# A change to a kernel

A Trainium2 kernel in raw Bass. Each change is traced through the code before it is run; then its result is given, and at the end why.

## The inputs

From the reference program:

~~~python
kernel_name = 'mk_xattn_ffn_d1_seqx_r8_6e47cb'
~~~

The reference program's inputs, by name, type and shape:

~~~text
x: float32 [4, 256, 128]
ctx_1024: float32 [4, 512, 128]
L0_xattn_cos: float32 [512, 32]
L0_xattn_sin: float32 [512, 32]
L0_xattn_ln_lat_g: float32 [128]
L0_xattn_ln_lat_b: float32 [128]
L0_xattn_ln_ctx_g: float32 [128]
L0_xattn_ln_ctx_b: float32 [128]
L0_xattn_Wq: float32 [128, 1024]
L0_xattn_Wkv: float32 [128, 2048]
L0_xattn_Wo: float32 [1024, 128]
L0_xattn_bo: float32 [128]
L0_ffn_gamma1: float32 [128]
L0_ffn_Wq: float32 [128, 128]
L0_ffn_bq: float32 [128]
L0_ffn_Wdown: float32 [128, 64]
L0_ffn_bdown: float32 [64]
L0_ffn_Wup: float32 [64, 256]
L0_ffn_bup: float32 [256]
L0_ffn_Wo: float32 [128, 128]
L0_ffn_bo: float32 [128]
L0_ffn_gamma2: float32 [128]
L0_ffn_Wg: float32 [128, 8]
L0_ffn_bg: float32 [8]
L0_ffn_We: float32 [8, 128, 128]
~~~

## The kernel

This version passes the check below. Parts that the changes do not touch are left out, as marked.

~~~python
import concourse.bass as bass
from concourse import mybir
from contextlib import ExitStack
fp32 = mybir.dt.float32
fp32r = mybir.dt.float32r
ALU = mybir.AluOpType
ACT = mybir.ActivationFunctionType
AX = mybir.AxisListType.X
NB = 4
NT = 256
NS = 512
D = 128
H = 16
DH = 64
HALF = DH // 2
INNER = H * DH
PAIRS = H // 2
NPAIR = NB * PAIRS
TT = NT // 128
SC = NS // 128
LN_EPS = 1e-5
RMS_EPS = 1e-6
# ... lines 23 to 28 left out
NE = 8
SCALE2 = GD ** -0.5
KV_AHEAD = 2
# ... lines 32 to 39 stand in the diff
def side_step(slot, pos):
    for b in range(NB):
        name = POST_STEPS.get((slot - PAIRS * (b + 1), pos))
        if name:
            return name, b
        name = PREP_STEPS.get((slot - PAIRS * (b - 1), pos)) if b else None
# ... lines 46 to 58 stand in the diff
    if p >= PAIRS - 2 and b + 1 < NB:
        first = 8 * (b + 1) + 2 * (p - (PAIRS - 2))
# ... lines 61 to 66 left out
def xattn_ffn(nc, x, ctx, cos, sin, ln_lat_g, ln_lat_b, ln_ctx_g, ln_ctx_b, Wq, Wkv, Wo, bo,
              gamma1, f_Wq, f_bq, f_Wdown, f_bdown, f_Wup, f_bup, f_Wo, f_bo, gamma2, f_Wg, f_bg, f_We, out):
    es = ExitStack()
    with es:
        def sb(name, shape, dt=fp32):
            return es.enter_context(nc.sbuf_tensor(name, shape, dt))
        def pb(name):
            return es.enter_context(nc.psum_tensor(name, [128, 512], fp32))
        def sem(name):
            return es.enter_context(nc.semaphore(name))
        x_in = sb("x_in", [128, NB * TT, D])
# ... lines 78 to 83 left out
        trig4 = prod[:, 1, INNER:2 * INNER].rearrange("p (w c r i) -> p w c r i", w=2, c=SC, r=4)
# ... lines 85 to 87 left out
        CTX_G, CTX_B, LAT_G, LAT_B, GAM1, GAM2 = (vec[:, i:i + 1] for i in range(6))
# ... lines 89 to 92 left out
        fbup_r = sb("fbup_r", [128, 2 * D])
        fbg_r = sb("fbg_r", [128, NE])
# ... lines 95 to 110 left out
        c_rstd = sb("c_rstd", [128, SC])
        ctx_n = sb("ctx_n", [128, SC, D])
# ... lines 113 to 121 stand in the diff
        ctxT = sb("ctxT", [128, 2, NS], fp32r)
        latT = sb("latT", [128, 2, NT], fp32r)
# ... lines 124 to 130 left out
        esum = sb("esum", [128, 4, 2, NT])
        u = sb("u", [128, PAIRS, NT])
        spread_f = u[:, :, 0:128]
        on = sb("on", [128, PAIRS, NT])
        moe = on[:, :, :].rearrange("p g n -> p (g n)").rearrange("p (t e d) -> p t e d", t=TT, e=NE)
        rec = sb("rec", [128, NT])
        recS = sb("recS", [128, 2, NT], fp32r)
        f_stat = sb("f_stat", [128, TT, 6])
# ... lines 139 to 151 stand in the diff
        att = sb("att", [128, TT, G, G])
        amax = sb("amax", [128, TT, G])
        aden = sb("aden", [128, TT, G])
        o2 = sb("o2", [128, TT, D])
        h2T = sb("h2T", [128, NT])
# ... lines 157 to 159 left out
        gate = sb("gate", [128, TT, NE])
        half_p = sb("half_p", [128, SC])
        sc_bank = [pb(f"sc{i}") for i in range(3)]
        pj_a = pb("pj_a")
# ... lines 164 to 170 stand in the diff
        s_const = sem("s_const")
# ... lines 172 to 182 left out
        s_lstat = sem("s_lstat")
        s_lrstd = sem("s_lrstd")
# ... lines 185 to 192 stand in the diff
        s_khi = sem("s_khi")
# ... lines 194 to 196 left out
        s_qlo = sem("s_qlo")
        s_vproj = sem("s_vproj")
        s_v = sem("s_v")
        s_score = sem("s_score")
        s_exp = sem("s_exp")
        s_clip = sem("s_clip")
        s_esum = sem("s_esum")
# ... lines 204 to 208 left out
        s_xb = sem("s_xb")
# ... lines 210 to 217 stand in the diff
        s_prod = sem("s_prod")
# ... lines 219 to 224 left out
        s_ss2 = sem("s_ss2")
# ... lines 226 to 231 stand in the diff
        s_moe = sem("s_moe")
        s_y = sem("s_y")
# ... lines 234 to 236 left out
        own_pool = sem("own_pool")
# ... lines 238 to 243 stand in the diff
            ctx_v = ctx.rearrange("b (c p) d -> p (b c) d", p=128)
            out_v = out.rearrange("b (t p) d -> b p t d", p=128)
            def load_ctx(b):
                if b >= 2:
                    sp.wait_ge(s_ctxn, b - 1)
                sp.dma_start(ctx_in[:, b % 2, :, :], ctx_v[:, SC * b:SC * b + SC, :]).then_inc(ld_ctx[b], 16)
            load_ctx(0)
            sp.dma_start(wk_in, Wkv[:, 0:INNER]).then_inc(ld["wk"], 16)
            sp.dma_start(x_in[:, :, :], x_v).then_inc(ld["x"], 16)
# ... lines 253 to 255 left out
            sp.dma_start(wv_in, Wkv[:, INNER:2 * INNER]).then_inc(ld["wv"], 16)
            load_ctx(1)
            sp.dma_start(wo[:, :, :], Wo.rearrange("(g p) n -> p g n", p=128)).then_inc(ld["wo"], 16)
            for dst, src in ((fwq[:, :], f_Wq), (fwdown[:, :], f_Wdown), (fwup[:, :], f_Wup), (fwo[:, :], f_Wo),
                             (fwg[:, :], f_Wg), (fwe[:, :, :], f_We.rearrange("e d f -> d e f"))):
                sp.dma_start(dst, src).then_inc(ld["ffn"], 16)
            sp.dma_start(bdown_c[:, :], f_bdown.rearrange("(p a) -> p a", a=1)).then_inc(ld["bias"], 16)
            for dst, row in ((bo_r, bo), (fbo_r, f_bo), (fbq_r, f_bq), (fbup_r, f_bup), (fbg_r, f_bg)):
                sp.dma_start(dst[:, :], row.rearrange("(a n) -> a n", a=1).to_broadcast([128, row.shape[0]]))\
                    .then_inc(ld["bias"], 16)
# ... lines 266 to 272 stand in the diff
        def _(pe):
# ... lines 274 to 328 left out
            def times_values(j):
                b, p = divmod(j, PAIRS)
                pe.wait_ge(s_clip, 2 * j + 2)
                pe.wait_ge(s_v, 8 * b + (4 if p < PAIRS // 2 else 8))
                if j:
                    pe.wait_ge(s_u, j)
                for c in range(SC):
                    for h in range(2):
                        col = 128 * p + DH * h
                        last = nc.tensor.matmul(pv_bank[DH * h:DH * h + DH, 0:NT], v[:, c, col:col + DH],
                                                e[:, (2 * j + h) % 4, c, :], start=(c == 0), stop=(c == SC - 1))
# ... lines 340 to 377 stand in the diff
                    if name == "norm0" and b == 0:
                        pe.wait_ge(s_spread, 1)
                    for i in range(2):
                        p = 2 * int(name[4]) + i
                        dst = side[:, i * NT:(i + 1) * NT]
                        nc.tensor.matmul(dst, spread[:, p, :], recS[:, 0, :], start=True, stop=False)
                        last = nc.tensor.matmul(dst, spread[:, p, :], recS[:, 1, :], start=False, stop=True)
                elif name == "out_proj":
                    if b == 0:
                        pe.wait_ge(ld["wo"], 16)
                    for t in range(TT):
                        for p in range(PAIRS):
                            last = nc.tensor.matmul(side[:, t * D:(t + 1) * D], on[:, p, 128 * t:128 * t + 128],
# ... lines 391 to 397 stand in the diff
                    for t in range(TT):
                        nc.tensor.matmul(side[:, t * D:(t + 1) * D], hT[:, 128 * t:128 * t + 128], fwq[:, :],
                                         start=True, stop=True)
                    last = nc.tensor.matmul(side[0:L, NT:2 * NT], fwdown[:, :], hT[:, :], start=True, stop=True)
                elif name == "keyval2":
                    for t in range(TT):
                        last = nc.tensor.matmul(side[:, 2 * D * t:2 * D * (t + 1)], dT[:, 128 * t:128 * t + 128],
# ... lines 405 to 418 stand in the diff
                                                start=True, stop=True)
                elif name.startswith("moe"):
# ... lines 421 to 427 stand in the diff
                    side_product(*step)
            for name, b in FIRST_STEPS:
# ... lines 430 to 449 left out
        def _(act):
            def own(ins):
                own.n += 1
                ins.then_inc(own_act, 1)
                act.wait_ge(own_act, own.n)
# ... lines 455 to 471 left out
            def value_copy(n):
# ... lines 473 to 477 left out
                nc.scalar.activation(v[:, c, 512 * half:512 * half + 512], pj_b[:, :], ACT.Copy).then_inc(s_v, 1)
            def exps(j, h):
                for half in range(2):
                    n = 4 * j + 2 * h + half
                    act.wait_ge(s_score, n + 1)
                    if j >= 2 and h == 0 and half == 0:
                        act.wait_ge(s_pv, j - 1)
                        act.wait_ge(s_esum, 2 * (j - 1))
                    nc.scalar.activation(e[:, (2 * j + h) % 4, 2 * half:2 * half + 2, :].rearrange("p c n -> p (c n)"),
                                         sc_bank[n % 3][:, :], ACT.Exp, scale=SCALE).then_inc(s_exp, 1)
# ... lines 488 to 553 stand in the diff
                take(name, b)
            act.wait_ge(ld["wq"], 16)
            wq_twice = wq_in.rearrange("k (h d) -> k h d", h=H)
            for t in range(2):
                nc.scalar.activation(wqD[:, 0, :, t, :], wq_twice, ACT.Copy).then_inc(s_wqhi, 1)
            take(*FIRST_STEPS[3])
            act.wait_ge(ld["wv"], 16)
            nc.scalar.activation(wvS[:, 0, :], wv_in, ACT.Copy).then_inc(s_wvhi, 1)
            def second_layer(slot):
                for b in range(NB):
                    r = slot - PAIRS * (b + 1)
                    if r in (5, 6):
                        t = r - 5
                        act.wait_ge(s_attm, TT * b + t + 1)
                        a = att[:, t, :, :].rearrange("p h g -> p (h g)")
# ... lines 569 to 575 stand in the diff
            for slot in range(-KV_AHEAD, LAST_SLOT):
                if 0 <= slot < NPAIR:
# ... lines 578 to 600 left out
        def weighted_values(engine, t, hh):
            v_v = kv2[:, t, :].rearrange("p (g c) -> p c g", g=G)[:, GD:2 * GD, :]
            return engine.tensor_tensor(
                prod[:, t, 1024 * hh:1024 * hh + 1024].rearrange("p (h d g) -> p h d g", h=G // 2, d=GD),
                att[:, t, 8 * hh:8 * hh + 8, :].unsqueeze(2).to_broadcast([128, G // 2, GD, G]),
                v_v.unsqueeze(1).to_broadcast([128, G // 2, GD, G]), ALU.mult)
        @block.vector
        def _(dve):
            def own(ins):
                own.n += 1
                ins.then_inc(own_dve, 1)
                dve.wait_ge(own_dve, own.n)
# ... lines 613 to 615 left out
            def statistics(mv, stat, tiles):
                for t, tile in enumerate(tiles):
                    last = nc.vector.bn_stats(stat[:, t, :], tile)
                own(last)
                for t in range(len(tiles)):
                    last = nc.vector.bn_aggr(mv[:, t, :], stat[:, t, :])
                return last
            def normalise(dst, src, mv, rstd, n):
                for t in range(n):
                    last = nc.vector.tensor_scalar(dst[:, t, :], src[:, t, :], mv[:, t, 0:1], rstd[:, t:t + 1],
                                                   ALU.subtract, ALU.mult)
                return last
            def ctx_statistics(b):
                dve.wait_ge(ld_ctx[b], 16)
                statistics(c_mv, c_stat, [ctx_in[:, b % 2, c, :] for c in range(SC)]).then_inc(s_cstat, 1)
# ... lines 631 to 667 stand in the diff
                    dve.wait_ge(s_kproj, 2 * j + i + 1)
                    nc.vector.tensor_tensor(dst[:, j % 2, :], bank[:, :], trig[:, :], ALU.mult).then_inc(s_kmul, 1)
# ... lines 670 to 690 left out
            def tokens(b):
                return x_in[:, TT * b:TT * b + TT, :]
            def side_taken(slot, pos):
                step = side_step(slot, pos)
# ... lines 695 to 698 left out
            def twice(row):
# ... lines 700 to 753 stand in the diff
                                            ALU.subtract).then_inc(s_glm, 1)
            def gates(b):
# ... lines 756 to 758 left out
                nc.vector.tensor_tensor(gate[:, :, :], gl[:, :, :], gden[:, :].unsqueeze(2).to_broadcast([128, TT, NE]),
                                        ALU.mult).then_inc(s_gate, 1)
# ... lines 761 to 773 left out
            def reduce_outputs(b, t):
                o_t = o2[:, t, :].rearrange("p (h d) -> p h d", h=G)
                for hh in range(2):
                    pr = prod[:, t, 1024 * hh:1024 * hh + 1024].rearrange("p (h d g) -> p h d g", h=G // 2, d=GD)
                    last = nc.vector.tensor_reduce(o_t[:, 8 * hh:8 * hh + 8, :], pr, AX, ALU.add)
                own(last)
# ... lines 780 to 800 stand in the diff
                    if (r, when) == (0, "late"):
# ... lines 802 to 811 stand in the diff
                        own(last)
                    if (r, when) == (4, "late"):
                        reduce_logits(b, 0)
# ... lines 815 to 835 stand in the diff
                nc.vector.tensor_copy(trig4[:, 0, :, r, :], cos_in[:, :, :]).then_inc(s_trig, 1)
            for r in range(4):
                nc.vector.tensor_scalar(trig4[:, 1, :, r, :], sin_in[:, :, :], -1.0 if r % 2 == 0 else 1.0,
                                        None, ALU.mult).then_inc(s_trig, 1)
# ... lines 840 to 844 left out
            for s in range(2):
                src = f(wkA[:, s, :]).rearrange("k (h t i) -> k h t i", t=2, i=HALF)
                dst = wkB[:, s, :].rearrange("k (h t i) -> k h t i", t=2, i=HALF)
# ... lines 848 to 855 stand in the diff
            split_latT(0)
            for slot in range(-KV_AHEAD, LAST_SLOT):
# ... lines 858 to 882 left out
                if more:
                    if p == 1:
                        ctx_statistics(b + 1)
# ... lines 886 to 894 stand in the diff
        def _(pool):
            def own(ins):
                own.n += 1
                ins.then_inc(own_pool, 1)
                pool.wait_ge(own_pool, own.n)
            own.n = 0
            def inverse_root(dst, var, eps):
                own(nc.gpsimd.tensor_scalar_add(dst, var, eps))
                return nc.gpsimd.tensor_tensor(dst, dst, half_p[:, 0:dst.shape[1]], ALU.pow)
# ... lines 904 to 913 stand in the diff
            nc.gpsimd.memset(half_p[:, :], -0.5)
            own(nc.gpsimd.memset(ident[:, :], 0.0))
# ... lines 916 to 923 stand in the diff
            pool.wait_ge(s_wvhi, 1)
# ... lines 925 to 938 left out
            def chunk_sums(j, h):
                n = 2 * j + h
                pool.wait_ge(s_clip, n + 1)
                if j >= 2 and h == 0:
                    pool.wait_ge(s_sum, j // 2)
# ... lines 944 to 950 stand in the diff
                    n //= 2
                    own(nc.gpsimd.tensor_tensor(moe[:, t, 0:n, :], moe[:, t, 0:n, :], moe[:, t, n:2 * n, :], ALU.add))
                nc.gpsimd.tensor_tensor(x_in[:, TT * b + t, :], x_in[:, TT * b + t, :], moe[:, t, 0, :], ALU.add)\
                    .then_inc(s_y, 1)
            def second_layer(slot, part):
                for b in range(NB):
                    r = slot - PAIRS * (b + 1)
                    if (r, part) == (1, 0):
                        if b == 0:
                            pool.wait_ge(ld["bias"], 16 * 6)
                        pool.wait_ge(s_latn, b + 1)
                        tokens = x_in[:, TT * b:TT * b + TT, :]
                        nc.gpsimd.tensor_tensor(tokens, tokens, bo_r[:, :].unsqueeze(1).to_broadcast([128, TT, D]),
# ... lines 964 to 1017 stand in the diff
        'L0_ffn_Wo', 'L0_ffn_bo', 'L0_ffn_gamma2', 'L0_ffn_Wg', 'L0_ffn_bg', 'L0_ffn_We']
_OUTS = [((4, 256, 128), 'float32')]
def kernel(**inputs):
# ... lines 1021 to 1026 left out
    for name in _INS:
        a = _np.ascontiguousarray(inputs[name])
        arrays[f"in_{name}_dram"] = a
        args.append(nc.dram_tensor(f"in_{name}_dram", a.shape, _mybir.dt.from_np(a.dtype), kind="ExternalInput").ap())
    for i, (shape, dtype) in enumerate(_OUTS):
        dt = _mybir.dt.from_np(_np.dtype(dtype))
        args.append(nc.dram_tensor(f"out_{i}_dram", shape, dt, kind="ExternalOutput").ap())
# ... lines 1034 to 1037 left out
~~~

## The check

Each version is built for the chip and then run in the instruction-level simulator with its race detector on. The run must end, and the outputs must be finite and agree with the reference within bounds. A version can fail by a data race, a semaphore race, a deadlock, NaN or inf, wrong values, a read of memory that it has not written, or a refusal by the build. The simulator fills memory that was never written with NaN and refuses most reads of bytes that still belong to an earlier tile.

## Change 1, to the kernel above

~~~diff
--- before.py
+++ after.py
@@ -32,8 +32,8 @@
 LAST_SLOT = NPAIR + 2 * PAIRS
 POST_STEPS = {
     (0, "c"): "norm0", (1, "a"): "norm1", (1, "b"): "norm2", (1, "c"): "norm3", (2, "a"): "out_proj",
-    (2, "c"): "h_T", (3, "a"): "query_down", (3, "c"): "keyval2", (10, "b"): "o_T", (11, "b"): "out_proj2",
-    (12, "a"): "h2_T", (12, "c"): "gate", (13, "a"): "moe0", (13, "c"): "moe1", (14, "a"): "moe2", (14, "b"): "moe3",
+    (2, "c"): "h_T", (3, "a"): "query_down", (3, "c"): "keyval2", (8, "a"): "o_T", (8, "b"): "out_proj2",
+    (10, "b"): "h2_T", (11, "b"): "gate", (12, "a"): "moe0", (12, "c"): "moe1", (13, "a"): "moe2", (13, "c"): "moe3",
 }
 PREP_STEPS = {(4, "b"): "ctx_T", (5, "b"): "lat_T"}
 FIRST_STEPS = [("ctx_T", 0), ("cos_T", 0), ("sin_T", 0), ("lat_T", 0)]
@@ -46,13 +46,26 @@
         if name:
             return name, b
     return None
+TAIL_BANKS = {
+    ("moe1", NB - 2): 1, ("moe3", NB - 2): 1,
+    ("norm0", NB - 1): 1, ("norm1", NB - 1): 2, ("norm2", NB - 1): 3, ("norm3", NB - 1): 4, ("out_proj", NB - 1): 5,
+    ("h_T", NB - 1): 2, ("query_down", NB - 1): 3, ("keyval2", NB - 1): 4, ("o_T", NB - 1): 2,
+    ("out_proj2", NB - 1): 3, ("h2_T", NB - 1): 4, ("gate", NB - 1): 5,
+    ("moe0", NB - 1): 0, ("moe1", NB - 1): 1, ("moe2", NB - 1): 2, ("moe3", NB - 1): 3,
+}
+SIDE_BANKS = 6
 def side_order():
-    order = list(FIRST_STEPS)
+    steps = list(FIRST_STEPS)
     for slot in range(-KV_AHEAD, LAST_SLOT):
         for pos in "abc":
             if side_step(slot, pos):
-                order.append(side_step(slot, pos))
-    return {step: n for n, step in enumerate(order)}
+                steps.append(side_step(slot, pos))
+    order, used = {}, [0] * SIDE_BANKS
+    for step in steps:
+        k = TAIL_BANKS.get(step, 0)
+        order[step] = (k, used[k])
+        used[k] += 1
+    return order
 SIDE = side_order()
 def value_units(slot):
     b, p = divmod(slot, PAIRS)
@@ -113,9 +126,7 @@
         l_stat = sb("l_stat", [128, TT, 6])
         l_mv = sb("l_mv", [128, TT, 2])
         l_rstd = sb("l_rstd", [128, TT])
-        l2_mv = sb("l2_mv", [128, TT, 2])
         l2_rstd = sb("l2_rstd", [128, TT])
-        lat_1 = sb("lat_1", [128, TT, D])
         lat_2 = sb("lat_2", [128, TT, D])
         ctxT_f = sb("ctxT_f", [128, NS])
         latT_f = sb("latT_f", [128, NT])
@@ -139,13 +150,13 @@
         f_mv = sb("f_mv", [128, TT, 2])
         f_rstd = sb("f_rstd", [128, TT])
         xl = sb("xl", [128, 2, TT, D])
-        ss1 = sb("ss1", [128, TT])
         rr1 = sb("rr1", [128, TT])
         ss2 = sb("ss2", [128, TT])
         rr2 = sb("rr2", [128, TT])
         hn = sb("hn", [128, TT, D])
         hT = sb("hT", [128, NT])
         oT = sb("oT", [128, NT])
+        hn2 = sb("hn2", [128, TT, D])
         q2 = sb("q2", [128, TT, D])
         dT = sb("dT", [L, NT])
         kv2 = sb("kv2", [128, TT, 2 * D])
@@ -164,7 +175,7 @@
         pj_b = pb("pj_b")
         pv_bank = pb("pv")
         sum_bank = pb("sums")
-        side = pb("side")
+        side_banks = [pb("side")] + sc_bank + [pj_a, pj_b]
         ld = {n: sem(f"ld_{n}") for n in ("wk", "trig", "x", "wv", "wq", "bias", "wo", "ffn")}
         ld_ctx = [sem(f"ld_ctx{b}") for b in range(NB)]
         ld_vec = [sem(f"ld_vec{i}") for i in range(6)]
@@ -185,8 +196,8 @@
         s_latn = sem("s_latn")
         s_ctxT = sem("s_ctxT")
         s_latT = sem("s_latT")
-        s_side = sem("s_side")
-        s_side_free = sem("s_side_free")
+        s_side = [sem(f"s_side{k}") for k in range(SIDE_BANKS)]
+        s_side_free = [sem(f"s_side_free{k}") for k in range(SIDE_BANKS)]
         s_kproj = sem("s_kproj")
         s_kmul = sem("s_kmul")
         s_krot = sem("s_krot")
@@ -210,8 +221,6 @@
         s_fstat = sem("s_fstat")
         s_frstd = sem("s_frstd")
         s_xl = sem("s_xl")
-        s_ss1 = sem("s_ss1")
-        s_rr1 = sem("s_rr1")
         s_hn = sem("s_hn")
         s_xlb = sem("s_xlb")
         s_q2 = sem("s_q2")
@@ -226,6 +235,7 @@
         s_rr2 = sem("s_rr2")
         s_hn2 = sem("s_hn2")
         s_x23 = sem("s_x23")
+        s_mix = sem("s_mix")
         s_glm = sem("s_glm")
         s_gle = sem("s_gle")
         s_gate = sem("s_gate")
@@ -238,6 +248,12 @@
         def f(ap):
             return ap.bitcast(fp32)
         block = es.enter_context(nc.Block())
+        def made(name, b):
+            k, n = SIDE[name, b]
+            return s_side[k], n + 1
+        def taken(name, b):
+            k, n = SIDE[name, b]
+            return s_side_free[k], n + 1
         @block.sync
         def _(sp):
             x_v = x.rearrange("b (t p) d -> p (b t) d", p=128)
@@ -266,7 +282,10 @@
             for b in range(2, NB):
                 load_ctx(b)
             for b in range(NB):
-                sp.wait_ge(s_y, TT * (b + 1))
+                if b < NB - 1:
+                    sp.wait_ge(s_y, TT * (b + 1))
+                else:
+                    sp.wait_ge(s_mix, TT * NE)
                 sp.dma_start(out_v[b], x_in[:, TT * b:TT * b + TT, :]).then_inc(s_out, 16)
             sp.wait_ge(s_out, 16 * NB)
         @block.tensor
@@ -340,38 +359,55 @@
                 last.then_inc(s_pv, 1)
             def sums(j):
                 b, p = divmod(j, PAIRS)
-                pe.wait_ge(s_esum, 2 * j + 2)
+                if j < NPAIR - 1:
+                    pe.wait_ge(s_esum, 2 * j + 2)
+                    source, chunks = esum, 2
+                else:
+                    pe.wait_ge(s_clip, 2 * j + 2)
+                    source, chunks = e, SC
                 if p == 1 and b:
                     pe.wait_ge(s_rec, b)
                 if j == 1:
                     pe.wait_ge(s_const, 2)
                 w = sum_rows[:, 24 - 8 * (p // 2):56 - 8 * (p // 2)]
-                for c in range(2):
+                for c in range(chunks):
                     for g in range(4):
                         last = nc.tensor.matmul(sum_bank[32 * g:32 * g + 32, 0:NT], w,
-                                                esum[:, (2 * (j - 1) + g) % 4, c, :],
-                                                start=(p == 1 and c == 0), stop=(p == PAIRS - 1 and c == 1))
+                                                source[:, (2 * (j - 1) + g) % 4, c, :],
+                                                start=(p == 1 and c == 0), stop=(p == PAIRS - 1 and c == chunks - 1))
                 last.then_inc(s_sum, 1)
-            def transposes(tiles):
+            def transposes(side, tiles):
                 for t, tile in enumerate(tiles):
                     last = nc.tensor.transpose(side[:, 128 * t:128 * t + 128], tile, ident[:, :])
                 return last
             def side_product(name, b):
-                n = SIDE[name, b]
+                k, n = SIDE[name, b]
+                side = side_banks[k]
+                source = {"out_proj": "norm3", "query_down": "h_T", "keyval2": "query_down", "out_proj2": "o_T",
+                          "gate": "h2_T"}.get(name)
+                if source:
+                    pe.wait_ge(*taken(source, b))
                 if n:
-                    pe.wait_ge(s_side_free, n)
+                    pe.wait_ge(s_side_free[k], n)
+                elif 1 <= k <= 3:
+                    pe.wait_ge(s_exp, 4 * NPAIR)
+                elif k == 4:
+                    pe.wait_ge(s_qlo, NPAIR)
+                elif k == 5:
+                    pe.wait_ge(s_kmul, 2 * NPAIR)
+                    pe.wait_ge(s_v, 8 * NB)
                 if name == "ctx_T":
                     if b == 0:
                         pe.wait_ge(s_const, 1)
                     pe.wait_ge(s_ctxn, b + 1)
-                    last = transposes([ctx_n[:, c, :] for c in range(SC)])
+                    last = transposes(side, [ctx_n[:, c, :] for c in range(SC)])
                 elif name in ("cos_T", "sin_T"):
                     which = int(name == "sin_T")
                     pe.wait_ge(s_trig, 4 * (which + 1))
-                    last = transposes([trig4[:, which, c, :, :].rearrange("p r i -> p (r i)") for c in range(SC)])
+                    last = transposes(side, [trig4[:, which, c, :, :].rearrange("p r i -> p (r i)") for c in range(SC)])
                 elif name == "lat_T":
                     pe.wait_ge(s_latn, b + 1)
-                    last = transposes([lat_2[:, t, :] for t in range(TT)])
+                    last = transposes(side, [lat_2[:, t, :] for t in range(TT)])
                 elif name.startswith("norm"):
                     if name == "norm0":
                         pe.wait_ge(s_recS, b + 1)
@@ -391,7 +427,7 @@
                                                     wo[:, p, :], start=(p == 0), stop=(p == PAIRS - 1))
                 elif name == "h_T":
                     pe.wait_ge(s_hn, b + 1)
-                    last = transposes([hn[:, t, :] for t in range(TT)])
+                    last = transposes(side, [hn[:, t, :] for t in range(TT)])
                 elif name == "query_down":
                     if b == 0:
                         pe.wait_ge(ld["ffn"], 16 * 6)
@@ -405,14 +441,14 @@
                                                 fwup[:, :], start=True, stop=True)
                 elif name == "o_T":
                     pe.wait_ge(s_o2, b + 1)
-                    last = transposes([o2[:, t, :] for t in range(TT)])
+                    last = transposes(side, [o2[:, t, :] for t in range(TT)])
                 elif name == "out_proj2":
                     for t in range(TT):
                         last = nc.tensor.matmul(side[:, t * D:(t + 1) * D], oT[:, 128 * t:128 * t + 128], fwo[:, :],
                                                 start=True, stop=True)
                 elif name == "h2_T":
                     pe.wait_ge(s_hn2, b + 1)
-                    last = transposes([hn[:, t, :] for t in range(TT)])
+                    last = transposes(side, [hn2[:, t, :] for t in range(TT)])
                 elif name == "gate":
                     for t in range(TT):
                         last = nc.tensor.matmul(side[:, t * NE:(t + 1) * NE], h2T[:, 128 * t:128 * t + 128], fwg[:, :],
@@ -421,7 +457,7 @@
                     t, half = divmod(int(name[3]), 2)
                     w = fwe[:, 4 * half:4 * half + 4, :].rearrange("d e f -> d (e f)")
                     last = nc.tensor.matmul(side[:, :], h2T[:, 128 * t:128 * t + 128], w, start=True, stop=True)
-                last.then_inc(s_side, 1)
+                last.then_inc(s_side[k], 1)
             def side_at(slot, pos):
                 step = side_step(slot, pos)
                 if step:
@@ -488,66 +524,67 @@
             def attention_copy(j):
                 act.wait_ge(s_pv, j + 1)
                 if j >= PAIRS:
-                    act.wait_ge(s_side_free, SIDE[f"norm{j % PAIRS // 2}", j // PAIRS - 1] + 1)
+                    act.wait_ge(*taken(f"norm{j % PAIRS // 2}", j // PAIRS - 1))
                 nc.scalar.activation(u[:, j % PAIRS, :], pv_bank[:, 0:NT], ACT.Copy).then_inc(s_u, 1)
             def side_taken(slot, pos):
                 step = side_step(slot, pos)
                 if step:
                     take(*step)
             def take(name, b):
-                full = SIDE[name, b] + 1
+                k = SIDE[name, b][0]
+                side, free = side_banks[k], s_side_free[k]
                 if name == "ctx_T":
-                    act.wait_ge(s_side, full)
+                    act.wait_ge(*made(name, b))
                     if b == 0:
                         act.wait_ge(ld_vec[0], 16)
                         act.wait_ge(ld_vec[1], 16)
                     else:
                         act.wait_ge(s_ctxT, b)
                     nc.scalar.activation(ctxT_f[:, :], side[:, :], ACT.Identity, scale=CTX_G, bias=CTX_B)\
-                        .then_inc(s_side_free, 1)
+                        .then_inc(free, 1)
                 elif name in ("cos_T", "sin_T"):
-                    act.wait_ge(s_side, full)
+                    act.wait_ge(*made(name, b))
                     dst = cosT if name == "cos_T" else sinT
-                    nc.scalar.activation(dst[:, :], side[:, :], ACT.Copy).then_inc(s_side_free, 1)
+                    nc.scalar.activation(dst[:, :], side[:, :], ACT.Copy).then_inc(free, 1)
                 elif name == "lat_T":
-                    act.wait_ge(s_side, full)
+                    act.wait_ge(*made(name, b))
                     if b == 0:
                         act.wait_ge(ld_vec[2], 16)
                         act.wait_ge(ld_vec[3], 16)
                     else:
                         act.wait_ge(s_latT, b)
                     nc.scalar.activation(latT_f[:, :], side[:, 0:NT], ACT.Identity, scale=LAT_G, bias=LAT_B)\
-                        .then_inc(s_side_free, 1)
+                        .then_inc(free, 1)
                 elif name == "h_T":
                     if b == 0:
                         act.wait_ge(ld_vec[4], 16)
-                    act.wait_ge(s_side, full)
-                    nc.scalar.activation(hT[:, :], side[:, 0:NT], ACT.Copy, scale=GAM1).then_inc(s_side_free, 1)
+                    act.wait_ge(*made(name, b))
+                    nc.scalar.activation(hT[:, :], side[:, 0:NT], ACT.Copy, scale=GAM1).then_inc(free, 1)
                 elif name == "query_down":
                     if b == 0:
                         act.wait_ge(ld["bias"], 16 * 6)
                     act.wait_ge(s_q2, b + 1)
                     nc.scalar.activation(dT[:, :], side[0:L, NT:2 * NT], ACT.Identity, bias=bdown_c[:, :])\
-                        .then_inc(s_side_free, 1)
+                        .then_inc(free, 1)
                 elif name == "o_T":
-                    act.wait_ge(s_side, full)
-                    nc.scalar.activation(oT[:, :], side[:, 0:NT], ACT.Copy).then_inc(s_side_free, 1)
+                    act.wait_ge(*made(name, b))
+                    nc.scalar.activation(oT[:, :], side[:, 0:NT], ACT.Copy).then_inc(free, 1)
                 elif name == "h2_T":
                     if b == 0:
                         act.wait_ge(ld_vec[5], 16)
-                    act.wait_ge(s_side, full)
-                    nc.scalar.activation(h2T[:, :], side[:, 0:NT], ACT.Copy, scale=GAM2).then_inc(s_side_free, 1)
-                elif name.startswith("moe"):
+                    act.wait_ge(*made(name, b))
+                    nc.scalar.activation(h2T[:, :], side[:, 0:NT], ACT.Copy, scale=GAM2).then_inc(free, 1)
+                elif name.startswith("moe") and b < NB - 1:
                     t, half = divmod(int(name[3]), 2)
                     if name == "moe0":
                         act.wait_ge(s_gate, b + 1)
                     if half == 0 and b:
                         act.wait_ge(s_y, TT * (b - 1) + t + 1)
-                    act.wait_ge(s_side, full)
+                    act.wait_ge(*made(name, b))
                     for i in range(4):
                         last = nc.scalar.activation(moe[:, t, 4 * half + i, :], side[:, D * i:D * i + D], ACT.Copy,
                                                     scale=gate[:, t, 4 * half + i:4 * half + i + 1])
-                        last.then_inc(s_side_free if i == 3 else s_moe, 1)
+                        last.then_inc(free if i == 3 else s_moe, 1)
             act.wait_ge(ld["wk"], 16)
             nc.scalar.activation(wkA[:, 0, :], wk_in, ACT.Copy).then_inc(s_wkhi, 1)
             for name, b in FIRST_STEPS[:3]:
@@ -569,7 +606,7 @@
                         nc.scalar.activation(a, a, ACT.Exp, scale=SCALE2).then_inc(s_atte, 1)
             def gate_exps(slot):
                 for b in range(NB):
-                    if slot - PAIRS * (b + 1) == 12:
+                    if slot - PAIRS * (b + 1) == 11:
                         act.wait_ge(s_glm, b + 1)
                         a = gl[:, :, :].rearrange("p t n -> p (t n)")
                         nc.scalar.activation(a, a, ACT.Exp).then_inc(s_gle, 1)
@@ -631,37 +668,33 @@
             def ctx_normalise(b):
                 dve.wait_ge(s_crstd, b + 1)
                 if b:
-                    dve.wait_ge(s_side, SIDE["ctx_T", b - 1] + 1)
+                    dve.wait_ge(*made("ctx_T", b - 1))
                 normalise(ctx_n, ctx_in[:, b % 2, :, :], c_mv, c_rstd, SC).then_inc(s_ctxn, 1)
             def tokens_statistics(b):
                 if b == 0:
                     dve.wait_ge(ld["x"], 16)
                 statistics(l_mv, l_stat, [x_in[:, TT * b + t, :] for t in range(TT)]).then_inc(s_lstat, 1)
-            def tokens_first_norm(b):
-                dve.wait_ge(s_lrstd, 2 * b + 1)
-                own(normalise(lat_1, x_in[:, TT * b:TT * b + TT, :], l_mv, l_rstd, TT))
-                statistics(l2_mv, l_stat, [lat_1[:, t, :] for t in range(TT)]).then_inc(s_lstat, 1)
-            def tokens_second_norm(b):
-                dve.wait_ge(s_lrstd, 2 * b + 2)
+            def tokens_normalise(b):
+                dve.wait_ge(s_lrstd, b + 1)
                 if b:
-                    dve.wait_ge(s_side, SIDE["lat_T", b - 1] + 1)
-                normalise(lat_2, lat_1, l2_mv, l2_rstd, TT).then_inc(s_latn, 1)
+                    dve.wait_ge(*made("lat_T", b - 1))
+                normalise(lat_2, x_in[:, TT * b:TT * b + TT, :], l_mv, l2_rstd, TT).then_inc(s_latn, 1)
             def split_ctxT(b):
-                dve.wait_ge(s_side_free, SIDE["ctx_T", b] + 1)
+                dve.wait_ge(*taken("ctx_T", b))
                 if b:
                     dve.wait_ge(s_kproj, 2 * PAIRS * b)
                     dve.wait_ge(s_vproj, 8 * b)
                 own(nc.vector.tensor_copy(ctxT[:, 0, :], ctxT_f[:, :]))
                 split_lo(ctxT[:, 1, :], ctxT_f[:, :], ctxT[:, 0, :]).then_inc(s_ctxT, 1)
             def split_latT(b):
-                dve.wait_ge(s_side_free, SIDE["lat_T", b] + 1)
+                dve.wait_ge(*taken("lat_T", b))
                 if b:
                     dve.wait_ge(s_qproj, PAIRS * b)
                 own(nc.vector.tensor_copy(latT[:, 0, :], latT_f[:, :]))
                 split_lo(latT[:, 1, :], latT_f[:, :], latT[:, 0, :]).then_inc(s_latT, 1)
             def key_products(j):
                 if j == 0:
-                    dve.wait_ge(s_side_free, SIDE["sin_T", 0] + 1)
+                    dve.wait_ge(*taken("sin_T", 0))
                 if j >= 2:
                     dve.wait_ge(s_krot, j - 1)
                 for i, (dst, bank, trig) in enumerate(((kcos, pj_a, cosT), (ksin, pj_b, sinT))):
@@ -700,54 +733,55 @@
                 return row[:, :].unsqueeze(1).to_broadcast([128, TT, row.shape[1]])
             def square_sums(ss, src):
                 for t in range(TT):
-                    last = nc.vector.tensor_tensor_reduce(out=hn[:, t, :], in0=src[:, t, :], in1=src[:, t, :], scale=1.0,
+                    last = nc.vector.tensor_tensor_reduce(out=hn2[:, t, :], in0=src[:, t, :], in1=src[:, t, :], scale=1.0,
                                                           scalar=0.0, op0=ALU.mult, op1=ALU.add,
                                                           accum_out=ss[:, t:t + 1])
                 return last
             def take(name, b):
-                full = SIDE[name, b] + 1
+                k = SIDE[name, b][0]
+                side, free = side_banks[k], s_side_free[k]
                 if name.startswith("norm"):
                     i = int(name[4])
                     dve.wait_ge(s_u, PAIRS * b + 2 * i + 2)
                     if i == 0 and b:
-                        dve.wait_ge(s_side, SIDE["out_proj", b - 1] + 1)
+                        dve.wait_ge(*made("out_proj", b - 1))
                     if i == 0 and b >= 2:
                         dve.wait_ge(s_y, TT * (b - 1))
-                    dve.wait_ge(s_side, full)
+                    dve.wait_ge(*made(name, b))
                     nc.vector.tensor_tensor(flat(on[:, 2 * i:2 * i + 2, :]), flat(u[:, 2 * i:2 * i + 2, :]),
-                                            side[:, :], ALU.mult).then_inc(s_side_free, 1)
+                                            side[:, :], ALU.mult).then_inc(free, 1)
                 elif name == "out_proj":
                     dve.wait_ge(s_xb, b + 1)
-                    dve.wait_ge(s_side, full)
+                    dve.wait_ge(*made(name, b))
                     nc.vector.tensor_tensor(flat(tokens(b)), side[:, 0:NT], flat(tokens(b)), ALU.add)\
-                        .then_inc(s_side_free, 1)
+                        .then_inc(free, 1)
                 elif name == "query_down":
                     if b == 0:
                         dve.wait_ge(ld["bias"], 16 * 6)
                     if b:
                         dve.wait_ge(s_prod, b)
-                    dve.wait_ge(s_side, full)
+                    dve.wait_ge(*made(name, b))
                     nc.vector.tensor_tensor(q2[:, :, :], side[:, 0:NT].rearrange("p (t n) -> p t n", t=TT),
                                             twice(fbq_r), ALU.add).then_inc(s_q2, 1)
                 elif name == "keyval2":
                     if b:
                         dve.wait_ge(s_prod2, b)
-                    dve.wait_ge(s_side, full)
+                    dve.wait_ge(*made(name, b))
                     nc.vector.tensor_tensor(kv2[:, :, :], side[:, :].rearrange("p (t n) -> p t n", t=TT),
-                                            twice(fbup_r), ALU.add).then_inc(s_side_free, 1)
-                    dve.wait_ge(s_side_free, full)
+                                            twice(fbup_r), ALU.add).then_inc(free, 1)
+                    dve.wait_ge(*taken(name, b))
                 elif name == "out_proj2":
                     dve.wait_ge(s_xlb, b + 1)
-                    dve.wait_ge(s_side, full)
+                    dve.wait_ge(*made(name, b))
                     nc.vector.tensor_tensor(flat(xl[:, b % 2, :, :]), side[:, 0:NT], flat(xl[:, b % 2, :, :]), ALU.add)\
-                        .then_inc(s_side_free, 1)
-                    dve.wait_ge(s_side_free, full)
+                        .then_inc(free, 1)
+                    dve.wait_ge(*taken(name, b))
                     square_sums(ss2, xl[:, b % 2, :, :]).then_inc(s_ss2, 1)
                 elif name == "gate":
-                    dve.wait_ge(s_side, full)
+                    dve.wait_ge(*made(name, b))
                     nc.vector.tensor_tensor(gl[:, :, :], side[:, 0:TT * NE].rearrange("p (t n) -> p t n", t=TT),
-                                            twice(fbg_r), ALU.add).then_inc(s_side_free, 1)
-                    dve.wait_ge(s_side_free, full)
+                                            twice(fbg_r), ALU.add).then_inc(free, 1)
+                    dve.wait_ge(*taken(name, b))
                     own(nc.vector.tensor_reduce(gmax[:, :], gl[:, :, :], AX, ALU.max))
                     nc.vector.tensor_tensor(gl[:, :, :], gl[:, :, :],
                                             gmax[:, :].unsqueeze(2).to_broadcast([128, TT, NE]),
@@ -780,21 +814,32 @@
                 return nc.vector.tensor_tensor(o_t, o_t, aden[:, t, :].unsqueeze(2).to_broadcast([128, G, GD]),
                                                ALU.mult)
             def layer_norm_statistics(b):
-                dve.wait_ge(s_side_free, SIDE["out_proj", b] + 1)
+                dve.wait_ge(*taken("out_proj", b))
                 statistics(f_mv, f_stat, [tokens(b)[:, t, :] for t in range(TT)]).then_inc(s_fstat, 1)
             def layer_norm(b):
                 dve.wait_ge(s_frstd, b + 1)
+                normalise(hn, tokens(b), f_mv, rr1, TT).then_inc(s_hn, 1)
                 if b >= 2:
                     dve.wait_ge(s_x23, b - 1)
-                    dve.wait_ge(s_side, SIDE["h2_T", b - 2] + 1)
                 normalise(xl[:, b % 2, :, :], tokens(b), f_mv, f_rstd, TT).then_inc(s_xl, 1)
-                dve.wait_ge(s_xl, b + 1)
-                square_sums(ss1, xl[:, b % 2, :, :]).then_inc(s_ss1, 1)
-            def scale_rows(src, rr, ready, b, done):
-                dve.wait_ge(ready, b + 1)
+            def root_norm(b):
+                dve.wait_ge(s_rr2, b + 1)
                 for t in range(TT):
-                    last = nc.vector.tensor_scalar(hn[:, t, :], src[:, t, :], rr[:, t:t + 1], None, ALU.mult)
-                last.then_inc(done, 1)
+                    last = nc.vector.tensor_scalar(hn2[:, t, :], xl[:, b % 2, t, :], rr2[:, t:t + 1], None, ALU.mult)
+                last.then_inc(s_hn2, 1)
+            def mix_experts(b):
+                dve.wait_ge(s_x23, b + 1)
+                dve.wait_ge(s_gate, b + 1)
+                for i in range(NE):
+                    for t in range(TT):
+                        if i % 4 == 0:
+                            dve.wait_ge(*made(f"moe{2 * t + i // 4}", b))
+                        if i:
+                            dve.wait_ge(s_mix, TT * (i - 1) + t + 1)
+                        side = side_banks[SIDE[f"moe{2 * t + i // 4}", b][0]]
+                        row = x_in[:, TT * b + t, :]
+                        nc.vector.scalar_tensor_tensor(row, side[:, D * (i % 4):D * (i % 4) + D],
+                                                       gate[:, t, i:i + 1], row, ALU.mult, ALU.add).then_inc(s_mix, 1)
             def second_layer(slot, when):
                 for b in range(NB):
                     r = slot - PAIRS * (b + 1)
@@ -802,10 +847,8 @@
                         reciprocals(b)
                     if (r, when) == (2, "early"):
                         layer_norm_statistics(b)
-                    if (r, when) == (2, "mid"):
+                    if (r, when) == (2, "late"):
                         layer_norm(b)
-                    if (r, when) == (2, "late"):
-                        scale_rows(xl[:, b % 2, :, :], rr1, s_rr1, b, s_hn)
                     if (r, when) == (3, "end"):
                         for hh in range(2):
                             last = products(nc.vector, 0, hh)
@@ -815,21 +858,22 @@
                     if (r, when) == (5, "late"):
                         dve.wait_ge(s_prod, b + 1)
                         reduce_logits(b, 1)
-                    if (r, when) == (6, "late"):
                         weight_sums(b, 0)
                         for hh in range(2):
                             last = weighted_values(nc.vector, 0, hh)
                         own(last)
+                    if (r, when) == (6, "late"):
                         weight_sums(b, 1)
+                        reduce_outputs(b, 0)
                     if (r, when) == (7, "late"):
-                        reduce_outputs(b, 0)
-                    if (r, when) == (9, "late"):
                         dve.wait_ge(s_prod2, b + 1)
                         reduce_outputs(b, 1).then_inc(s_o2, 1)
+                    if (r, when) == (10, "first"):
+                        root_norm(b)
                     if (r, when) == (12, "first"):
-                        scale_rows(xl[:, b % 2, :, :], rr2, s_rr2, b, s_hn2)
-                    if (r, when) == (13, "first"):
                         gates(b)
+                    if (r, when) == (13, "late") and b == NB - 1:
+                        mix_experts(b)
             ctx_statistics(0)
             dve.wait_ge(ld["trig"], 32)
             for r in range(4):
@@ -848,8 +892,7 @@
                 for t in range(2):
                     last = nc.vector.tensor_copy(dst[:, :, t, :], src[:, :, 1 - t, :])
             last.then_inc(s_wk, 1)
-            tokens_first_norm(0)
-            tokens_second_norm(0)
+            tokens_normalise(0)
             dve.wait_ge(s_wqhi, 2)
             wq_v = wq_in.rearrange("k (h d) -> k h d", h=H)
             split_lo(wqD[:, 1, :, 0, :], wq_v, wqD[:, 0, :, 0, :]).then_inc(s_wq, 1)
@@ -886,9 +929,7 @@
                         tokens_statistics(b + 1)
                     if p == 2:
                         ctx_normalise(b + 1)
-                        tokens_first_norm(b + 1)
-                    if p == 3:
-                        tokens_second_norm(b + 1)
+                        tokens_normalise(b + 1)
                 side_taken(slot, "c")
                 second_layer(slot, "end")
         @block.gpsimd
@@ -904,10 +945,15 @@
             def ctx_rstd(b):
                 pool.wait_ge(s_cstat, b + 1)
                 inverse_root(c_rstd[:, :], c_mv[:, :, 1], LN_EPS).then_inc(s_crstd, 1)
-            def tokens_rstd(b, second):
-                pool.wait_ge(s_lstat, 2 * b + 1 + second)
-                dst, mv = ((l_rstd, l_mv), (l2_rstd, l2_mv))[second]
-                inverse_root(dst[:, :], mv[:, :, 1], LN_EPS).then_inc(s_lrstd, 1)
+            def two_norms(rstd, both, mv, eps):
+                own(inverse_root(rstd[:, :], mv[:, :, 1], LN_EPS))
+                own(nc.gpsimd.tensor_tensor(both[:, :], rstd[:, :], rstd[:, :], ALU.mult))
+                own(nc.gpsimd.tensor_tensor(both[:, :], both[:, :], mv[:, :, 1], ALU.mult))
+                own(inverse_root(both[:, :], both[:, :], eps))
+                return nc.gpsimd.tensor_tensor(both[:, :], both[:, :], rstd[:, :], ALU.mult)
+            def tokens_rstd(b):
+                pool.wait_ge(s_lstat, b + 1)
+                two_norms(l_rstd, l2_rstd, l_mv, LN_EPS).then_inc(s_lrstd, 1)
             def mean_square_root(dst, ss):
                 own(nc.gpsimd.tensor_scalar(dst[:, :], ss[:, :], 1.0 / D, RMS_EPS, ALU.mult, ALU.add))
                 return nc.gpsimd.tensor_tensor(dst[:, :], dst[:, :], half_p[:, 0:TT], ALU.pow)
@@ -916,8 +962,7 @@
             nc.gpsimd.affine_select(out=ident[:, :], in_=ident[:, :], compare_op=ALU.not_equal, fill=1.0, base=0,
                                     pattern=[[-1, 128]], channel_multiplier=1).then_inc(s_const, 1)
             ctx_rstd(0)
-            tokens_rstd(0, 0)
-            tokens_rstd(0, 1)
+            tokens_rstd(0)
             pool.wait_ge(s_wqhi, 2)
             nc.gpsimd.tensor_tensor(wqD[:, 1, :, 1, :], wq_in.rearrange("k (h d) -> k h d", h=H), f(wqD[:, 0, :, 1, :]),
                                     ALU.subtract).then_inc(s_wq, 1)
@@ -944,7 +989,7 @@
                 nc.gpsimd.tensor_tensor(esum[:, n % 4, :, :], e[:, n % 4, 0:2, :], e[:, n % 4, 2:4, :], ALU.add)\
                     .then_inc(s_esum, 1)
             def sum_experts(b, t):
-                pool.wait_ge(s_side_free, SIDE[f"moe{2 * t + 1}", b] + 1)
+                pool.wait_ge(*taken(f"moe{2 * t + 1}", b))
                 pool.wait_ge(s_moe, 6 * (TT * b + t + 1))
                 n = NE
                 while n > 1:
@@ -964,54 +1009,47 @@
                                                 ALU.add).then_inc(s_xb, 1)
                     if (r, part) == (2, 0):
                         pool.wait_ge(s_fstat, b + 1)
-                        inverse_root(f_rstd[:, :], f_mv[:, :, 1], LN_EPS).then_inc(s_frstd, 1)
-                        pool.wait_ge(s_ss1, b + 1)
-                        mean_square_root(rr1, ss1).then_inc(s_rr1, 1)
+                        two_norms(f_rstd, rr1, f_mv, RMS_EPS).then_inc(s_frstd, 1)
                     if (r, part) == (3, 0):
-                        pool.wait_ge(s_hn, b + 1)
+                        pool.wait_ge(s_xl, b + 1)
                         nc.gpsimd.tensor_tensor(xl[:, b % 2, :, :], xl[:, b % 2, :, :],
                                                 fbo_r[:, :].unsqueeze(1).to_broadcast([128, TT, D]), ALU.add)\
                             .then_inc(s_xlb, 1)
                     if r == 4:
                         if part == 0:
-                            pool.wait_ge(s_side_free, SIDE["keyval2", b] + 1)
+                            pool.wait_ge(*taken("keyval2", b))
                         last = products(nc.gpsimd, 1, part)
                         if part == 1:
                             last.then_inc(s_prod, 1)
-                    if r in (6, 7) and part == 0:
-                        if r == 6:
+                    if r == 6:
+                        if part == 0:
                             pool.wait_ge(s_atte, TT * b + 2)
-                        last = weighted_values(nc.gpsimd, 1, r - 6)
-                        if r == 7:
+                        last = weighted_values(nc.gpsimd, 1, part)
+                        if part == 1:
                             last.then_inc(s_prod2, 1)
-                    if (r, part) == (11, 1):
+                    if (r, part) == (9, 0):
                         pool.wait_ge(s_ss2, b + 1)
                         mean_square_root(rr2, ss2).then_inc(s_rr2, 1)
-                    if (r, part) == (12, 0):
-                        pool.wait_ge(s_ss2, b + 1)
                         tokens = x_in[:, TT * b:TT * b + TT, :]
                         nc.gpsimd.tensor_tensor(tokens, tokens, xl[:, b % 2, :, :], ALU.add).then_inc(s_x23, 1)
-                    if (r, part) == (14, 0):
-                        pool.wait_ge(s_x23, b + 1)
-                        sum_experts(b, 0)
-                    if (r, part) == (15, 0):
-                        sum_experts(b, 1)
+                    if r in (14, 15) and part == 0 and b < NB - 1:
+                        if r == 14:
+                            pool.wait_ge(s_x23, b + 1)
+                        sum_experts(b, r - 14)
             for slot in range(-KV_AHEAD, LAST_SLOT):
                 b, p = divmod(slot, PAIRS)
                 if slot + KV_AHEAD < NPAIR:
                     rotate(slot + KV_AHEAD)
-                if 0 <= slot < NPAIR:
+                if 0 <= slot < NPAIR - 2:
                     chunk_sums(slot, 0)
                 second_layer(slot, 0)
-                if 0 <= slot < NPAIR:
+                if 0 <= slot < NPAIR - 2:
                     chunk_sums(slot, 1)
                 second_layer(slot, 1)
                 if 0 <= b < NB - 1:
                     if p == 1:
                         ctx_rstd(b + 1)
-                        tokens_rstd(b + 1, 0)
-                    if p == 2:
-                        tokens_rstd(b + 1, 1)
+                        tokens_rstd(b + 1)
 _INS = ['x', 'ctx_1024', 'L0_xattn_cos', 'L0_xattn_sin', 'L0_xattn_ln_lat_g', 'L0_xattn_ln_lat_b',
         'L0_xattn_ln_ctx_g', 'L0_xattn_ln_ctx_b', 'L0_xattn_Wq', 'L0_xattn_Wkv', 'L0_xattn_Wo', 'L0_xattn_bo',
         'L0_ffn_gamma1', 'L0_ffn_Wq', 'L0_ffn_bq', 'L0_ffn_Wdown', 'L0_ffn_bdown', 'L0_ffn_Wup', 'L0_ffn_bup',
~~~

### Trace

1. The diff, in order.
- POST_STEPS: o_T moves to (8,a), out_proj2 (8,b), h2_T (10,b), gate (11,b), moe0..3 (12,a),(12,c),(13,a),(13,c).
- SIDE becomes a (bank, ordinal) pair. Six banks: side, sc0-2, pj_a, pj_b. `s_side` and `s_side_free` become lists.
- lat_1, l2_mv and ss1 go; hn2 [128,2,128] arrives. s_ss1 and s_rr1 go; s_mix arrives.
- The last output waits s_mix 16.
- `sums(31)` reads `e` instead of `esum`; Pool chunk sums stop at slot 29.
- PE gains source waits and first-use waits on the extra banks.
- ACT skips moe for b=3, and gate_exps moves to r=11.
- DVE: single token normalise; hn from tokens and rr1; hn2 for the second norm; attention steps earlier; `mix_experts` for b=3.
- Pool: `two_norms`, the weighted values both at r=6, rr2 and x23 at r=9, sum_experts for b<3 only.

2. Can two steps share a slot and position? `side_step` returns only one. For a following batch, r=8,10,11,12,13 are its r=0,2,3,4,5. Against (8,a),(8,b) stands norm0 at (0,c). Against (10,b) stand (2,a),(2,c). Against (11,b) stand (3,a),(3,c). Against moe at a and c of 12 and 13 stand ctx_T (4,b) and lat_T (5,b). None coincide.

3. Bank ordinals for the tail.
- Bank 1: norm0(3) slot 32, moe1(2) slot 36, moe3(2) slot 37, moe1(3) slot 44.
- Bank 2: norm1, h_T, o_T, moe2 of batch 3.
- Bank 3: norm2, query_down, out_proj2, moe3.
- Bank 4: norm3, keyval2, h2_T. Bank 5: out_proj, gate.

Every taken step adds exactly one to its free semaphore; query_down's comes from ACT after `s_q2`, so the DVE read is over too. moe2(3) waits free[2]>=3, met by norm1, h_T, o_T. moe1(3) waits free[1]>=3, met by norm0(3), moe1(2), moe3(2). The four steps of batch 3 that are never freed are last on their banks.

4. Do the borrowed banks still hold live attention data? Bank 1 opens with `pe.wait_ge(s_exp, 4 * NPAIR)` = 128, the total of 4 x 32, so every score has been read. Bank 4 waits s_qlo 32. Might the last key product on pj_a still be read? PE has already passed s_exp 128 for norm0(3), and the last scores need rotated keys, which need the key products. Bank 5 also waits s_kmul 64 and s_v 32, both exact totals.

5. Do the new source waits lose an order that one shared semaphore gave? Each reader of a copied operand now names it: out_proj waits norm3 taken, query_down h_T, keyval2 query_down, out_proj2 o_T, gate h2_T. norm0-2 are taken by DVE before norm3, on a strict FIFO queue as the Trainium skill describes it. The moe matmuls follow gate on PE, so h2T is covered.

6. `sums(31)`: slots (60+g)%4 = 0..3 hold pairs 30 and 31, and s_clip 64 covers both. The stop moves to c=3; start is false at p=7. `sums(29)` waits s_esum 60; Pool does slots 0..29, which is 60. `exps(31,0)` waits s_esum 60, `exps(30,0)` 58. No printed wait exceeds 60. Nothing rewrites e after pair 31. Is `e` a legal partner of `sum_rows`? Both dtypes stand in left-out lines. Pool reads `e` without the `f(...)` view that it uses for fp32r data such as wqD, which hints at plain fp32 without proving it.

7. `two_norms`: rstd, then rstd squared times var, then the inverse root with eps, then times rstd. After a first norm the mean is 0 and the variance is var·rstd², so both the double LN and the RMS factor are right. Each Pool step is followed by `own`. s_lstat and s_lrstd are now one per batch, and both waits read b+1. Pool's bo addition still waits s_latn, now raised by the only reader of x_in.

8. hn and hn2. `layer_norm(b)` dropped its wait on h2_T(b-2); that guarded hn, which h2_T no longer reads. The hn reader is h_T(b-1), behind query_down(b-1), which DVE has taken. hn2 is scratch for `square_sums(b)`; its reader h2_T(b-1) precedes gate(b-1), already taken by DVE. `root_norm` waits s_rr2, which follows s_ss2. Pool's fbo addition now waits s_xl, the write of xl it needs. xl[b%2] reuse still waits s_x23 b-1.

9. The attention moves. `weighted_values(nc.vector, 0, hh)` at r=5 needs exponentials of t=0. ACT makes them at r=5 from reduce_logits(b,0) at r=4. The wait inside `weight_sums` is left out. Pool at r=6 overwrites prod[:,1] after s_atte 2b+2, which follows reduce_logits(b,1). DVE at r=7 waits s_prod2, raised at r=6 part 1. s_o2 then comes at (7,late), before o_T at (8,a). o2 reuse follows out_proj2(b-1), taken by DVE.

10. A cycle at slot 8? PE (8,a) waits DVE slot 7; PE (8,b) waits ACT's take at 8a; DVE takes out_proj2 at 8b. Pool r=9 waits that s_ss2, DVE (10,first) waits Pool r=9, and PE (10,b) waits it. gate 11b, gate_exps at r=11, gates at (12,first), ACT moe0 at 12a: every edge points forward. The exact places of ACT and PE calls within a slot are left out.

11. moe shares bytes with on. ACT writes moe(b) from slot 8(b+1)+12; out_proj(b+1) reads at +10a, and ACT has waited for h_T(b+1) made at +10c. norm0(b+2) waits s_y 2(b+1), that is, after sum_experts(b). For b=3 that is s_y 4; moe(2) starts at slot 36, after out_proj(3) at slot 34.

12. `mix_experts(3)`: one PSUM input, one SBUF input and a [128,1] gate scalar; the Trainium skill allows one PSUM tensor input to VectorE. It waits s_x23 4, s_gate 4, and each bank made: banks 0 and 2 at i=0, banks 1 and 3 at i=4. For i=1,t=0 it waits s_mix 1, the previous write of that row. The total is 16, which the store waits for. PE moe3 at slot 45 needs nothing from DVE's late part of that slot, so no cycle forms. Eleven net semaphore additions and no net SBUF growth raise no space question.

13. Forecast. No printed line breaks. The riskiest new access is norm0(3) and its followers writing score and projection banks; `pe.wait_ge(s_exp, 4 * NPAIR)` closes it. The remaining doubts are e's dtype against sum_rows and call positions within a slot, both unseen. A pass is the likeliest result.

Verdict before the run: it passes the check (chance of passing: 77 in 100).

### Result

The version passed the check.

## Why change 1 passed

A near version failed with a data race:

~~~text
RaceCondition: Single-core race (core 0)
WRITE(on) without proper synchronization with prior op READ(on) which is PE instruction #1578, but this WRITE is only synchronized with PE instructions through #1565.
Prior Instruction I-2223 :  PE Matmult wait:S[s_v]>=32 out=[dt.float32@pj_b_set:[[512, 128], [1, 128]]] in=[dt.float32@wo_set:[[1024, 128], [1, 128]], dt.float32@on_set:[[2048, 128], [1, 128]]] start_tensor_calc=True stop_tensor_calc=False tile_size=(128, 128) tile_position=(0, 0) 
[cut]
~~~

From that version to this one:

~~~diff
--- before.py
+++ after.py
@@ -384,4 +384,8 @@
                 k, n = SIDE[name, b]
                 side = side_banks[k]
+                source = {"out_proj": "norm3", "query_down": "h_T", "keyval2": "query_down", "out_proj2": "o_T",
+                          "gate": "h2_T"}.get(name)
+                if source:
+                    pe.wait_ge(*taken(source, b))
                 if n:
                     pe.wait_ge(s_side_free[k], n)
@@ -826,4 +830,5 @@
             def mix_experts(b):
                 dve.wait_ge(s_x23, b + 1)
+                dve.wait_ge(s_gate, b + 1)
                 for i in range(NE):
                     for t in range(TT):
~~~

It could most easily have broken where `out_proj` of batch 3 moves to `pj_b`. With every step on `side`, `pe.wait_ge(s_side_free, n)` also told PE that norm0 to norm3 had been taken, so `on` was written. On bank 5 the ordinal is 0, and PE waits only `s_kmul` and `s_v`; neither says anything about DVE's writes of `on`.

The near version lacks the `source` lines. Its message shows a Matmult into `pj_b` reading `wo` and `on` behind `s_v` at 32, which is `out_proj` of batch 3. The later WRITE of `on` is tied to PE only through #1565, while the read is #1578. The write is not named. It is likely a DVE norm multiply, probably norm0's, since twelve matmuls of norm1 to norm3 would fill the gap if nothing else is numbered there.

`"out_proj": "norm3"` with `pe.wait_ge(*taken(source, b))` closes it; DVE takes norm0 to norm2 ahead of norm3 on a queue that the Trainium skill calls strict FIFO. The deciding rule, from the message, is that a read and a write of the same bytes on two different engines need proper synchronization, here a semaphore order. The added `s_gate` wait orders the gate values within DVE; leaving it out alone was not run.

On a chip. No chip run of this version is shown, and a pass in the simulator leaves that open.

The trace in hindsight. The forecast was right. Step 5 decided it, by naming the lost order and the `source` waits. Step 12 is false: "Eleven net semaphore additions". Two become twelve, two go and `s_mix` arrives, so nine. Step 7 is false twice. "the only reader of x_in" leaves out `tokens_statistics`, which is ordered earlier through `s_lstat` and `s_lrstd`. "Each Pool step is followed by `own`" leaves out the final multiply, which carries the caller's `then_inc`. Steps 4, 9 and 10 rest partly on left-out lines. The pass settles, for the check, the doubts about `e` beside `sum_rows` and about call positions within a slot.

To carry over. When steps that shared one PSUM bank and one semaphore are spread over several, list the orders that the shared count gave for other buffers, and find a wait for each consumer of a copied operand.
